# A change to a kernel

A Trainium2 kernel in Tile for eight cores. Each change is traced through the code before it is run; then its result is given, and at the end why.

## The inputs

From the reference program:

~~~python
kernel_name = 'mk_adaln_d1_jaxref_r4_de4731'
~~~

The reference program's inputs, by name, type and shape, before any split over the cores:

~~~text
L0_attn_x: bfloat16 [4, 1024, 512]
L0_attn_qn_g: bfloat16 [512]
L0_attn_qn_b: bfloat16 [512]
L0_attn_kvn_g: bfloat16 [512]
L0_attn_kvn_b: bfloat16 [512]
L0_attn_Wq: bfloat16 [512, 512]
L0_attn_bq: bfloat16 [512]
L0_attn_Wkv: bfloat16 [512, 1024]
L0_attn_bkv: bfloat16 [1024]
L0_attn_Wo: bfloat16 [512, 512]
L0_attn_bo: bfloat16 [512]
L0_attn_ln_g: bfloat16 [32]
L0_attn_ln_b: bfloat16 [32]
L0_ffn_w_gate: bfloat16 [2048, 512]
L0_ffn_w_up: bfloat16 [2048, 512]
L0_ffn_w_down: bfloat16 [512, 2048]
L0_c: bfloat16 [4, 512]
L0_wmod: bfloat16 [512, 3072]
~~~

## The kernel

This version passes the check below.

~~~python
from contextlib import ExitStack
import numpy as np
import ml_dtypes
import concourse.bass as bass
from concourse import mybir
from concourse.libnrt import (
    TRN2_NUM_CORES_PER_NODE,
    PhysicalAddress,
    get_dma_mask_from_physical,
    logical_to_physical_core_id,
)
from concourse.kernels.custom_comms.operand import DstId, remote_transfer
BF = mybir.dt.bfloat16
F32 = mybir.dt.float32
I32 = mybir.dt.int32
ALU = mybir.AluOpType
AF = mybir.ActivationFunctionType
ET = mybir.EngineType
ALL = [list(range(8))]
NODE = TRN2_NUM_CORES_PER_NODE
SHIFT = 36.0
GOOD = 8 * 8192 - 0.5
SCALE = 32.0 ** -0.5
def input_shard_spec():
    b = ("core_a", "core_b")
    e = ("core_a", "core_b", "hbm")
    return {
        "L0_attn_x": (b, None, None),
        "L0_ffn_w_gate": (e, None),
        "L0_ffn_w_up": (e, None),
        "L0_ffn_w_down": (None, e),
    }
def _tables():
    bf = ml_dtypes.bfloat16
    f = np.float32
    ident = np.eye(128, dtype=f)
    blk = np.kron(np.eye(4, dtype=f), np.ones((32, 32), f))
    cen = ident - blk / 32.0
    rot = np.zeros((128, 128), f)
    for i in range(64):
        rot[2 * i, 2 * i + 1] = -1.0
        rot[2 * i + 1, 2 * i] = 1.0
    cr = cen @ rot
    sel = np.kron(np.eye(4, dtype=f), np.ones((32, 1), f))
    selb = np.zeros((128, 512), f)
    for h in range(64):
        selb[h, 32 * (h % 16):32 * (h % 16) + 32] = 1.0
    consts = np.concatenate([ident, cen.T, cr.T, sel, selb], axis=1).astype(bf)
    freq = (np.arange(0, 32, 2, dtype=f) / f(32)) * np.log(f(30000.0)).astype(f)
    trig, mask = [], []
    for p in range(2):
        pos = (2 * np.arange(512) + p).astype(f)
        ang = (pos[:, None] * freq[None, :]).astype(f).astype(np.float64)
        ang = np.tile(np.repeat(ang, 2, axis=1), (1, 4)).T
        k = np.arange(128)[:, None]
        q = np.arange(128)[None, :]
        own = (k <= q).astype(f)
        oth = (k <= q).astype(f) if p == 1 else (k < q).astype(f)
        trig.append(np.concatenate([np.cos(ang), np.sin(ang)], axis=1))
        mask.append(np.concatenate([own, oth], axis=1))
    core = np.zeros((8, 4, 132), f)
    for r in range(8):
        core[r, r // 2, 0:128] = 1.0
        core[r, :, 128] = 0.25 if r in (0, 1, 6, 7) else 0.0
        core[r, :, 129] = 1.0 if r in (4, 5) else 0.0
    return consts, np.concatenate(trig, axis=0).astype(f), np.concatenate(mask, axis=0).astype(bf), core.reshape(32, 132)
def _phys(arm, rank):
    me = arm.logical
    return logical_to_physical_core_id(me - me % 8 + rank, arm.node_id_4, trn_type="TRN2")
def _send(cc, arm, rank, sem, src, dst):
    pd = _phys(arm, rank)
    mask = get_dma_mask_from_physical(arm.pa.phys, pd)
    pa = PhysicalAddress.from_phys(pd)
    cc.remote_dma_fused([remote_transfer(
        dst_ids=[DstId(rid=pa.rid, pnc=pa.pnc)], dma_engine_mask=mask,
        remote_sem=sem.sem, src=src, dst=dst)])
def _nmask(arm, src_rank, dst_rank):
    return bin(get_dma_mask_from_physical(_phys(arm, src_rank), _phys(arm, dst_rank))).count("1")
def kernel(tc, ins, outs):
    nc = tc.nc
    I = {k[3:]: v[:] for k, v in ins.items()}
    PE, V, S, G, SY = nc.tensor, nc.vector, nc.scalar, nc.gpsimd, nc.sync
    consts_np, trig_np, mask_np, core_np = _tables()
    d_const = nc.inline_tensor(consts_np, name="tab_const")
    d_trig = nc.inline_tensor(trig_np, name="tab_trig")
    d_mask = nc.inline_tensor(mask_np, name="tab_mask")
    d_core = nc.inline_tensor(core_np, name="tab_core")
    pid = nc.sync.partition_id()
    par = pid % 2
    PSUM = bass.MemoryType.PSUM
    with ExitStack() as es:
        pool = es.enter_context(tc.sbuf_pool(name="sb", bufs=1))
        wk = es.enter_context(tc.sbuf_pool(name="wk", bufs=2))
        psa = es.enter_context(tc.tile_pool(name="psa", bufs=3, space=PSUM))
        psv = es.enter_context(tc.tile_pool(name="psv", bufs=1, space=PSUM))
        pss = es.enter_context(tc.tile_pool(name="pss", bufs=2, space=PSUM))
        def sb(name, shape, dt=BF):
            return pool.tile(shape, dt, name=name)
        def pA(shape=(128, 512), dt=F32):
            return psa.tile(list(shape), dt, name="pa", tag="pa")
        def pS(shape=(128, 2, 512), dt=F32):
            return pss.tile(list(shape), dt, name="ps", tag="ps")
        x_sb = sb("x_sb", [128, 4, 512])
        rows = sb("rows", [40, 128])
        cst = sb("cst", [128, 900])
        trig = sb("trig", [128, 2, 512], F32)
        mtab = sb("mtab", [128, 2, 128])
        wm = sb("wm", [128, 4, 1024])
        wms = sb("wms", [128, 4, 256])
        core = sb("core", [4, 132], F32)
        wq = sb("wq", [128, 4, 512])
        wkk = sb("wkk", [128, 4, 512])
        wv = sb("wv", [128, 4, 512])
        wo = sb("wo", [128, 4, 512])
        wgu = sb("wgu", [128, 2, 2, 512])
        wg, wu = wgu[:, 0], wgu[:, 1]
        wd = sb("wd", [128, 4, 256])
        brow = sb("brow", [1, 1024])
        mine = sb("mine", [128, 3072])
        ev = [sb(f"ev{i}", [128, 8, 1024]) for i in range(3)]
        KV = 4 * 256 + 2 * 528
        kv = [sb(f"kv{f}", [128, KV]) for f in range(2)]
        kvr = [sb(f"kvr{f}", [128, KV]) for f in range(2)]
        fl_s = sb("fl_s", [1, 16], F32)
        fl_r = sb("fl_r", [1, 8, 16], F32)
        mm_s = sb("mm_s", [4, 2, 256])
        mm_r = sb("mm_r", [4, 8, 2, 256])
        ys = nc.dram_tensor("ys_gather", [4, 4, 128, 2, 512], BF, kind="Internal")
        ys2 = nc.dram_tensor("ys_again", [4, 4, 128, 2, 512], BF, kind="Internal")
        cc = es.enter_context(tc.collective(
            replica_groups=ALL, shared_outs=[*[e[:] for e in ev], *[k[:] for k in kvr], mm_r[:], fl_r[:], ys[:], ys2[:]], sems=12))
        with tc.manual_schedule(engines={ET.PE, ET.Activation, ET.DVE, ET.SP}):
            def v4(ap):
                return ap.rearrange("(k p) -> k p", p=128)
            G.dma_start(out=rows[0:16, :], in_=I["c"].rearrange("b (k p) -> (b k) p", p=128))
            SY.dma_start(out=cst[:], in_=d_const[:, :])
            wmv = I["wmod"].rearrange("(k p) n -> p k n", p=128)
            SY.dma_start(out=wm[:, :, 512:1024], in_=wmv[:, :, 512:1024])
            SY.dma_start(out=core[:], in_=d_core[bass.ds(pid * 4, 4), :])
            SY.dma_start(out=x_sb[:], in_=I["attn_x"][0].rearrange("(j p two) d -> p j (two d)", j=4, two=2)[:, :, bass.ds(par * 512, 512)])
            SY.dma_start(out=wm[:, :, 0:512], in_=wmv[:, :, 0:512])
            wkvv = I["attn_Wkv"].rearrange("(k p) n -> p k n", p=128)
            for i, n in enumerate(["attn_qn_g", "attn_qn_b", "attn_kvn_g", "attn_kvn_b", "attn_bq"]):
                G.dma_start(out=rows[16 + 4 * i:20 + 4 * i, :], in_=v4(I[n]))
            G.dma_start(out=rows[36:40, :], in_=v4(I["attn_bkv"][0:512]))
            lnrow = sb("lnrow", [2, 128])
            for i, n in enumerate(["attn_ln_g", "attn_ln_b"]):
                G.dma_start(out=lnrow[i:i + 1, :].rearrange("o (a d) -> o a d", a=4), in_=I[n].unsqueeze(0).unsqueeze(0).to_broadcast([1, 4, 32]))
            SY.dma_start(out=wg, in_=I["ffn_w_gate"].rearrange("(h p) d -> p h d", p=128))
            SY.dma_start(out=wu, in_=I["ffn_w_up"].rearrange("(h p) d -> p h d", p=128))
            SY.dma_start(out=wkk[:], in_=wkvv[:, :, 0:512])
            SY.dma_start(out=wd[:], in_=I["ffn_w_down"].rearrange("(k p) n -> p k n", p=128))
            SY.dma_start(out=wq[:], in_=I["attn_Wq"].rearrange("(k p) n -> p k n", p=128))
            SY.dma_start(out=trig[:], in_=d_trig[bass.ds(par * 128, 128), :].rearrange("p (c t) -> p c t", c=2))
            SY.dma_start(out=wv[:], in_=wkvv[:, :, 512:1024])
            SY.dma_start(out=wms[:], in_=wmv[:, :, bass.ds(pid * 256 + 1024, 256)])
            SY.dma_start(out=mtab[:], in_=d_mask[bass.ds(par * 128, 128), :].rearrange("p (c t) -> p c t", c=2))
            G.dma_start(out=brow[:, 0:512], in_=I["attn_bkv"][512:1024].unsqueeze(0))
            G.dma_start(out=brow[:, 512:1024], in_=I["attn_bo"].unsqueeze(0))
            SY.dma_start(out=wo[:], in_=I["attn_Wo"].rearrange("(k p) n -> p k n", p=128))
            ident = cst[:, 0:128]
            cenT = cst[:, 128:256]
            crT = cst[:, 256:384]
            sel = cst[:, 384:388]
            selb = cst[0:64, 388:900]
            ones_r = sb("ones_r", [1, 128])
            V.memset(ones_r[:], 1.0)
            for f in range(2):
                V.memset(kv[f][:, 1024:KV].rearrange("p (j h e) -> p j h e", j=2, h=16)[:, :, :, 32:33], 1.0)
            st1 = sb("st1", [128, 4, 2], F32)
            st2 = sb("st2", [128, 4, 2], F32)
            h_sb = sb("h_sb", [128, 4, 512])
            hnT = sb("hnT", [128, 4, 512])
            ca1 = sb("ca1", [128, 512])
            sa = sb("sa", [128, 512])
            c16 = sb("c16", [128, 16], F32)
            s_hi = sb("s_hi", [128, 4, 4])
            s_lo = sb("s_lo", [128, 4, 4])
            sbb = sb("sbb", [128, 4, 128])
            onehot = sb("onehot", [4, 128])
            nshift = sb("nshift", [128, 1], F32)
            V.memset(nshift[:], -SHIFT)
            ones_c = sb("ones_c", [128, 1], F32)
            V.memset(ones_c[:], 1.0)
            ones_cb = sb("ones_cb", [128, 1])
            V.memset(ones_cb[:], 1.0)
            V.memset(fl_s[:], 0.0)
            def stats(j, src, st):
                bs = wk.tile([128, 6], F32, name="bs")
                V.bn_stats(out=bs[:], in_=src[:, j, :])
                V.bn_aggr(out=st[:, j, :], in_=bs[:])
            def rsq_steps(v, y, t, it=2):
                V.tensor_scalar(out=t[:].bitcast(I32), in0=v.bitcast(I32), scalar1=1, scalar2=None, op0=ALU.logical_shift_right)
                yield
                V.tensor_scalar(out=y[:].bitcast(I32), in0=t[:].bitcast(I32), scalar1=-1.0, scalar2=float(0x5F3759DF), op0=ALU.mult, op1=ALU.add)
                yield
                for _ in range(it):
                    V.tensor_tensor(out=t[:], in0=y[:], in1=y[:], op=ALU.mult)
                    yield
                    V.scalar_tensor_tensor(out=t[:], in0=t[:], scalar=-0.5, in1=v, op0=ALU.mult, op1=ALU.mult)
                    yield
                    V.scalar_tensor_tensor(out=y[:], in0=t[:], scalar=1.5, in1=y[:], op0=ALU.add, op1=ALU.mult)
                    yield
            def run(*gens):
                gens = list(gens)
                while gens:
                    for g in list(gens):
                        try:
                            next(g)
                        except StopIteration:
                            gens.remove(g)
            def chain(*gens):
                for g in gens:
                    yield from g
            def rstd4(st, nm):
                v = wk.tile([128, 4], F32, name="rsv")
                y, t = sb("rs_y" + nm, [128, 4], F32), sb("rs_t" + nm, [128, 4], F32)
                V.tensor_scalar(out=v[:], in0=st[:, :, 1], scalar1=1e-5, scalar2=0.0, op0=ALU.add, op1=ALU.add)
                return y, rsq_steps(v[:], y, t)
            pc = pA((128, 16), BF)
            PE.transpose(pc[:], rows[0:16, :], ident[0:16, 0:16])
            pob = pA((128, 4), F32)
            ohc = sb("ohc", [128, 4], F32)
            V.tensor_copy(out=c16[:], in_=pc[:])
            th = sb("th", [128, 16], F32)
            S.activation(out=th[:], in_=c16[:], func=AF.Tanh, scale=0.5)
            V.tensor_copy(out=onehot[:], in_=core[:, 0:128])
            PE.matmul(pob[:], lhsT=onehot[:], rhs=ident[0:4, 0:4], start=True, stop=True)
            sl = sb("sl", [128, 16], F32)
            sown = sb("sown", [128, 4, 4], F32)
            sown1 = sb("sown1", [128, 4], F32)
            shv = s_hi[:].rearrange("p k b -> p b k")
            V.scalar_tensor_tensor(out=sl[:], in0=th[:], scalar=1.0, in1=c16[:], op0=ALU.add, op1=ALU.mult)
            V.tensor_copy(out=ohc[:], in_=pob[:])
            V.tensor_scalar(out=shv, in0=sl[:].rearrange("p (b k) -> p b k", b=4), scalar1=0.5, scalar2=0.0, op0=ALU.mult, op1=ALU.add)
            stats(0, x_sb, st1)
            V.tensor_tensor(out=sown[:], in0=s_hi[:], in1=ohc[:].unsqueeze(1).to_broadcast([128, 4, 4]), op=ALU.mult)
            V.reduce_sum(out=sown1[:], in_=sown[:], axis=mybir.AxisListType.X)
            V.tensor_copy(out=sbb[:], in_=sown1[:].unsqueeze(2).to_broadcast([128, 4, 128]))
            for j in range(1, 4):
                stats(j, x_sb, st1)
            r1, g1 = rstd4(st1, "a")
            run(g1)
            V.scalar_tensor_tensor(out=s_lo[:].rearrange("p k b -> p b k"), in0=sl[:].rearrange("p (b k) -> p b k", b=4), scalar=0.5, in1=shv, op0=ALU.mult, op1=ALU.subtract)
            for m, dst in ((1, ca1), (0, sa)):
                p = pA()
                for k in range(4):
                    PE.matmul(p[:], lhsT=sbb[:, k, :], rhs=wm[:, k, 512 * m:512 * m + 512], start=k == 0, stop=k == 3)
                if m == 1:
                    S.add(out=dst[:], in_=p[:], add=1.0)
                else:
                    S.copy(out=dst[:], in_=p[:])
            for j in (3, 0, 1, 2):
                V.tensor_scalar(out=h_sb[:, j], in0=x_sb[:, j], scalar1=st1[:, j, 0:1], scalar2=r1[:, j:j + 1], op0=ALU.subtract, op1=ALU.mult)
            G.tensor_tensor(out=h_sb[:, 3], in0=h_sb[:, 3], in1=ca1[:], op=ALU.mult)
            G.tensor_tensor(out=h_sb[:, 3], in0=h_sb[:, 3], in1=sa[:], op=ALU.add)
            colt = sb("colt", [128, 26], F32)
            pc = pA((128, 48), BF)
            PE.transpose(pc[:, 0:40], rows[0:40, :], ident[0:40, 0:40])
            PE.transpose(pc[:, 40:42], lnrow[:], ident[0:2, 0:2])
            V.tensor_copy(out=colt[:], in_=pc[:, 16:42])
            qg, qb, kg, kb = (colt[:, 4 * i:4 * i + 4] for i in range(4))
            lng, lnb = colt[:, 24:25], colt[:, 25:26]
            qkb = sb("qkb", [128, 2, 4])
            V.tensor_copy(out=qkb[:, 0], in_=qb)
            V.tensor_copy(out=qkb[:, 1], in_=kb)
            for h in range(2):
                pt = pA((128, 1024), BF)
                for n, w in enumerate((wg, wu)):
                    for k in range(4):
                        PE.transpose(pt[:, n * 512 + k * 128:n * 512 + k * 128 + 128], w[:, h, 128 * k:128 * k + 128], ident)
                S.copy(out=mine[:, 1024 * h:1024 * h + 1024], in_=pt[:])
            for j in range(4):
                if j < 3:
                    V.tensor_tensor(out=h_sb[:, j], in0=h_sb[:, j], in1=ca1[:], op=ALU.mult)
                    V.tensor_tensor(out=h_sb[:, j], in0=h_sb[:, j], in1=sa[:], op=ALU.add)
                stats(j, h_sb, st2)
            waits = []
            pt = pA((128, 1024), BF)
            for h in range(2):
                for k in range(4):
                    PE.transpose(pt[:, h * 512 + k * 128:h * 512 + k * 128 + 128], wd[:, k, 128 * h:128 * h + 128], ident)
            S.mul(out=mine[:, 2048:3072], in_=pt[:], mul=0.5)
            for i in range(3):
                n = cc.remote_dma_broadcast_einops(ev[i][:], mine[:, 1024 * i:1024 * i + 1024], remote_sem=cc.sems[7 + i], repeat="R p f -> S p R f")
                waits.append((cc.sems[7 + i], n, ev[i][:]))
            pb = pA((128, 8), F32)
            bqk = sb("bqk", [128, 8], F32)
            for g in range(4):
                for k in range(4):
                    PE.matmul(pb[:, 4 + g:5 + g], lhsT=wkk[:, k, 128 * g:128 * g + 128], rhs=qkb[:, 1, k:k + 1], start=k == 0, stop=k == 3)
            for k in range(4):
                G.tensor_scalar(out=wkk[:, k], in0=wkk[:, k], scalar1=kg[:, k:k + 1], scalar2=0.0, op0=ALU.mult, op1=ALU.add)
            for g in range(4):
                for k in range(4):
                    PE.matmul(pb[:, g:g + 1], lhsT=wq[:, k, 128 * g:128 * g + 128], rhs=qkb[:, 0, k:k + 1], start=k == 0, stop=k == 3)
            for k in range(4):
                G.tensor_scalar(out=wq[:, k], in0=wq[:, k], scalar1=qg[:, k:k + 1], scalar2=0.0, op0=ALU.mult, op1=ALU.add)
            bv2 = sb("bv2", [1, 512])
            def v_prep():
                pv = pA((1, 512), F32)
                for k in range(4):
                    PE.matmul(pv[:], lhsT=qkb[:, 1, k:k + 1], rhs=wv[:, k, :], start=k == 0, stop=False)
                PE.matmul(pv[:], lhsT=ones_r[:, 0:1], rhs=brow[:, 0:512], start=False, stop=True)
                S.copy(out=bv2[:], in_=pv[:])
                for k in range(4):
                    G.tensor_scalar(out=wv[:, k], in0=wv[:, k], scalar1=kg[:, k:k + 1], scalar2=0.0, op0=ALU.mult, op1=ALU.add)
            v_prep()
            if True:
                pm = pA((4, 256), F32)
                for i in range(8):
                    PE.matmul(pm[:], lhsT=(s_hi if i < 4 else s_lo)[:, i % 4, :], rhs=wms[:, i % 4, :], start=i == 0, stop=i == 7)
                m0 = wk.tile([4, 256], F32, name="xh")
                m1 = wk.tile([4, 256], F32, name="xh")
                m2 = wk.tile([4, 256], F32, name="m2", bufs=1)
                S.copy(out=m0[:], in_=pm[:])
            r2, g2_ = rstd4(st2, "b")
            run(g2_)
            for j in range(4):
                hn = wk.tile([128, 512], BF, name="hn")
                V.tensor_scalar(out=hn[:], in0=h_sb[:, j], scalar1=st2[:, j, 0:1], scalar2=r2[:, j:j + 1], op0=ALU.subtract, op1=ALU.mult)
                pt = pA((128, 4, 128), BF)
                for k in range(4):
                    PE.transpose(pt[:, k, :], hn[:, 128 * k:128 * k + 128], ident)
                S.copy(out=hnT[:, :, 128 * j:128 * j + 128], in_=pt[:])
            V.tensor_tensor(out=bqk[:], in0=pb[:], in1=colt[:, 16:24], op=ALU.add)
            ep = sb("ep", [128, 4], F32)
            V.tensor_tensor(out=ep[:], in0=st2[:, :, 0], in1=st2[:, :, 0], op=ALU.mult)
            V.tensor_tensor(out=ep[:], in0=ep[:], in1=st2[:, :, 1], op=ALU.add)
            V.tensor_scalar(out=ep[:], in0=ep[:], scalar1=1e-20, scalar2=512.0 * SCALE / 1e-5, op0=ALU.max, op1=ALU.mult)
            V.reciprocal(out=ep[:], in_=ep[:])
            def mod_dve():
                V.tensor_scalar(out=m1[:], in0=m0[:], scalar1=0.0, scalar2=2.0, op0=ALU.is_ge, op1=ALU.mult)
                V.scalar_tensor_tensor(out=m2[:], in0=m0[:], scalar=-1.0, in1=m0[:], op0=ALU.mult, op1=ALU.max)
                V.tensor_scalar(out=m2[:], in0=m2[:], scalar1=core[:, 128:129], scalar2=0.0, op0=ALU.max, op1=ALU.add)
                V.tensor_scalar(out=m1[:], in0=m1[:], scalar1=-1.0, scalar2=0.0, op0=ALU.add, op1=ALU.add)
                V.tensor_tensor(out=m0[:], in0=m1[:], in1=m2[:], op=ALU.mult)
                V.tensor_scalar(out=m0[:], in0=m0[:], scalar1=core[:, 129:130], scalar2=0.0, op0=ALU.add, op1=ALU.add)
                V.tensor_copy(out=mm_s[:, 0], in_=m0[:])
                V.tensor_tensor(out=mm_s[:, 1], in0=m0[:], in1=mm_s[:, 0], op=ALU.subtract)
                n0 = cc.remote_dma_broadcast_einops(mm_r[:].rearrange("p r c n -> p r (c n)"), mm_s[:].rearrange("p c n -> p (c n)"), remote_sem=cc.sems[0], repeat="R p f -> S p R f")
                waits.append((cc.sems[0], n0, mm_r[:]))
                yield
            run(mod_dve())
            qT = sb("qT", [128, 4, 512])
            kTv = [kv[f][:, 0:1024].rearrange("p (g t) -> p g t", g=4) for f in range(2)]
            vAv = [kv[f][:, 1024:KV].rearrange("p (j h e) -> p j h e", j=2, h=16) for f in range(2)]
            kTr = [kvr[f][:, 0:1024].rearrange("p (g t) -> p g t", g=4) for f in range(2)]
            vAr = [kvr[f][:, 1024:KV].rearrange("p (j h e) -> p j h e", j=2, h=16) for f in range(2)]
            Q = {}
            def proj(w, f):
                wt, off = (wkk, 4) if w == "k" else (wq, 0)
                t0 = 256 * f
                t1 = wk.tile([128, 4, 256], BF, name="t1")
                t2 = wk.tile([128, 4, 256], BF, name="t2")
                tr = [trig[:, c, t0:t0 + 256].unsqueeze(1).to_broadcast([128, 2, 256]) for c in range(2)]
                for gp in range(2):
                    pa = pA((128, 2, 256))
                    A = wk.tile([128, 2, 256], F32, name="Aqk", bufs=3)
                    for g in (2 * gp, 2 * gp + 1):
                        for k in range(4):
                            PE.matmul(pa[:, g % 2], lhsT=wt[:, k, 128 * g:128 * g + 128], rhs=hnT[:, k, t0:t0 + 256], start=k == 0, stop=k == 3)
                    for g in (2 * gp, 2 * gp + 1):
                        S.activation(out=A[:, g % 2], in_=pa[:, g % 2], func=AF.Identity, bias=bqk[:, off + g:off + g + 1])
                    G.tensor_tensor(out=t2[:, 2 * gp:2 * gp + 2], in0=A[:], in1=tr[1], op=ALU.mult)
                    V.tensor_tensor(out=t1[:, 2 * gp:2 * gp + 2], in0=A[:], in1=tr[0], op=ALU.mult)
                Q[w, f] = (t1, t2)
                yield
            def rot(w, f):
                t1, t2 = Q[w, f]
                pr = pS((128, 4, 256))
                if f == 0:
                    rc = wk.tile([128, 4, 256], F32, name="rc" + w, bufs=1)
                elif w == "k":
                    rc = wgu[:].rearrange("p a b d -> p (a b d)").bitcast(F32).rearrange("p (g t) -> p g t", g=4)
                else:
                    rc = wkk[:].rearrange("p a d -> p (a d)").bitcast(F32).rearrange("p (g t) -> p g t", g=4)
                sq = wk.tile([128, 4, 256], BF, name="sq" + w, bufs=1)
                for gp in range(2):
                    PE.matmul(pr[:, 2 * gp:2 * gp + 2], lhsT=cenT, rhs=t1[:, 2 * gp:2 * gp + 2], start=True, stop=False)
                    PE.matmul(pr[:, 2 * gp:2 * gp + 2], lhsT=crT, rhs=t2[:, 2 * gp:2 * gp + 2], start=False, stop=True)
                S.activation(out=sq[:], in_=pr[:], func=AF.Square)
                S.copy(out=rc[:], in_=pr[:])
                Q[w, f] = (rc, sq)
                yield
            def var(f):
                pq = pA((128, 2, 2, 16))
                vv = wk.tile([128, 2, 2, 16], F32, name="vv", bufs=1)
                for i, w in enumerate("kq"):
                    rc, sq = Q[w, f]
                    for j in range(2):
                        for g in range(4):
                            PE.matmul(pq[:, j, i, 4 * g:4 * g + 4], lhsT=sq[:, g, 128 * j:128 * j + 128], rhs=sel, start=True, stop=True)
                V.scalar_tensor_tensor(out=vv[:].rearrange("p j w h -> p j (w h)"), in0=pq[:].rearrange("p j w h -> p j (w h)"), scalar=1.0 / 32.0,
                                       in1=ep[:, 2 * f:2 * f + 2].unsqueeze(2).to_broadcast([128, 2, 32]), op0=ALU.mult, op1=ALU.add)
                y = wk.tile([128, 2, 2, 16], F32, name="rs_yqk", bufs=1)
                t = wk.tile([128, 2, 2, 16], F32, name="rs_tqk", bufs=1)
                yield from (rsq_steps(vv[:].rearrange("p j w h -> p (j w h)"), y[:].rearrange("p j w h -> p (j w h)"), t[:].rearrange("p j w h -> p (j w h)")))
                rr = wk.tile([128, 2, 2, 2, 16], BF, name="rr", bufs=1)
                V.tensor_copy(out=rr[:, :, :, 0, :], in_=y[:])
                V.tensor_tensor(out=rr[:, :, :, 1, :], in0=y[:], in1=rr[:, :, :, 0, :], op=ALU.subtract)
                Q["rr", f] = rr
                yield
            def bct(f):
                rr = Q["rr", f]
                prr = pA((64, 2, 128), BF)
                for j in range(2):
                    PE.transpose(prr[:, j, :], rr[:, j].rearrange("p w c h -> p (w c h)"), ident)
                rrT = wk.tile([64, 256], BF, name="rrT", bufs=1)
                V.tensor_copy(out=rrT[:], in_=prr[:].rearrange("h j t -> h (j t)"))
                Q["rrT", f] = rrT
                yield
            def scale(w, f):
                rrT, rc = Q["rrT", f], Q[w, f][0]
                o = 0 if w == "k" else 32
                t0 = 256 * f
                for gp in range(2):
                    pg = pA((128, 2, 256))
                    for g2 in range(2):
                        g = 2 * gp + g2
                        PE.matmul(pg[:, g2], lhsT=selb[o:o + 32, 128 * g:128 * g + 128], rhs=rrT[o:o + 32, :], start=True, stop=True, tile_position=(o, 0))
                    if w == "k":
                        V.scalar_tensor_tensor(out=kTv[f][:, 2 * gp:2 * gp + 2, :], in0=pg[:], scalar=lng, in1=rc[:, 2 * gp:2 * gp + 2], op0=ALU.mult, op1=ALU.mult)
                    else:
                        q_ = wk.tile([128, 2, 256], F32, name="Aqk", bufs=3)
                        V.scalar_tensor_tensor(out=q_[:], in0=pg[:], scalar=lng, in1=rc[:, 2 * gp:2 * gp + 2], op0=ALU.mult, op1=ALU.mult)
                        V.tensor_scalar(out=qT[:, 2 * gp:2 * gp + 2, t0:t0 + 256], in0=q_[:], scalar1=lnb, scalar2=0.0, op0=ALU.add, op1=ALU.add)
                    yield
            def v_gen(f):
                for j in range(2):
                    pa = pA()
                    for k in range(4):
                        PE.matmul(pa[:], lhsT=hnT[:, k, 256 * f + 128 * j:256 * f + 128 * j + 128], rhs=wv[:, k, :], start=k == 0, stop=False)
                    PE.matmul(pa[:], lhsT=ones_r[:], rhs=bv2[:], start=False, stop=True)
                    S.copy(out=vAv[f][:, j, :, 0:32], in_=pa[:].rearrange("p (h e) -> p h e", h=16))
                    yield
            def exchange(f):
                for arm in tc.SwitchCoreId([ET.Pool], n=NODE):
                    r = arm.logical % 8
                    _send(cc, arm, r ^ 1, cc.sems[1 + f], kv[f][:], kvr[f][:])
                    cc.wait_inc(cc.sems[1 + f], _nmask(arm, r ^ 1, r), acquire=[kvr[f][:]])
                yield
            ga = sb("ga", [128, 512], F32)
            gb = sb("gb", [128, 512], F32)
            cbsb = sb("cbsb", [128, 8], F32)
            x2 = sb("x2", [128, 4, 512], F32)
            def mod_rest():
                for s0, dst in ((0, ga), (6, gb)):
                    p = pA()
                    for c in range(2):
                        PE.matmul(p[:], lhsT=onehot[:], rhs=mm_r[:, s0:s0 + 2, c, :], start=c == 0, stop=c == 1)
                    S.copy(out=dst[:], in_=p[:])
                    yield
                pc = pA((128, 8))
                for i in range(8):
                    s0 = (4 if i < 4 else 2) + (i % 4) // 2
                    for c in range(2):
                        PE.matmul(pc[:, i:i + 1], lhsT=mm_r[:, s0, c, 128 * (i % 2):128 * (i % 2) + 128], rhs=onehot[:, 0:1], start=c == 0, stop=c == 1)
                V.tensor_copy(out=cbsb[:], in_=pc[:])
                yield
            lall = sb("lall", [128, 4, 2, 8], F32)
            h2T = h_sb
            def normalise(po, hh, atok, l):
                ao = wk.tile([128, 8, 33], F32, name="ao")
                V.tensor_copy(out=ao[:], in_=po[:])
                V.reciprocal(out=l, in_=ao[:, :, 32])
                V.tensor_tensor(out=atok[:, :, 2 * hh:2 * hh + 2, :].rearrange("p g r e -> p r g e"),
                                in0=ao[:, :, 0:32].rearrange("p (r g) e -> p r g e", r=2),
                                in1=l.rearrange("p (r g) -> p r g", r=2).unsqueeze(3).to_broadcast([128, 2, 4, 32]), op=ALU.mult)
            def out_proj(jq, atok):
                pt = pA((128, 4, 128), BF)
                for g in range(4):
                    PE.transpose(pt[:, g, :], atok[:, g].rearrange("p r e -> p (r e)"), ident)
                aT = wk.tile([128, 4, 128], BF, name="aT")
                V.tensor_copy(out=aT[:], in_=pt[:])
                yield
                yield
                pa = pA()
                for g in range(4):
                    PE.matmul(pa[:], lhsT=aT[:, g, :], rhs=wo[:, g, :], start=g == 0, stop=False)
                PE.matmul(pa[:], lhsT=ones_r[:], rhs=brow[:, 512:1024], start=False, stop=True)
                tf = wk.tile([128, 512], F32, name="Aqk", bufs=3)
                V.tensor_tensor(out=tf[:], in0=pa[:], in1=ga[:], op=ALU.mult)
                V.tensor_tensor(out=x2[:, jq], in0=tf[:], in1=x_sb[:, jq], op=ALU.add)
                yield jq
            def attn(jqs):
                units = [(jq, hh) for jq in jqs for hh in range(2)]
                state = {}
                todo = []
                def av(job):
                    jq, hh, n, n_kb, s, j, pt = job
                    if n == 0:
                        state["po"] = psv.tile([128, 8, 33], F32, name="po", tag="pv")
                    po = state["po"]
                    vt = (vAv, vAr)[s][j // 2]
                    for rr in range(2):
                        for g in range(4):
                            PE.matmul(po[:, rr * 4 + g, :], lhsT=pt[:, rr, g, :], rhs=vt[:, j % 2, 4 * g + 2 * hh + rr, :],
                                      start=n == 0 and rr == 0 and g == 0, stop=n == n_kb - 1 and rr == 1 and g == 3, skip_group_check=True)
                    if n == n_kb - 1:
                        if hh == 0:
                            state["atok"] = wk.tile([128, 4, 4, 32], BF, name="hn")
                        normalise(po, hh, state["atok"], lall[:, jq, hh, :])
                        if hh == 1:
                            state["out"] = out_proj(jq, state["atok"])
                masks = []
                def mask(pt, s):
                    pv_ = pt[:].rearrange("p r g q -> p (r g) q")
                    V.tensor_tensor(out=pv_, in0=pv_, in1=mtab[:, s, :].unsqueeze(1).to_broadcast([128, 8, 128]), op=ALU.mult)
                def out_step():
                    if "out" in state:
                        try:
                            return next(state["out"])
                        except StopIteration:
                            del state["out"]
                for jq, hh in units:
                    kbs = [(s, j) for j in range(jq, -1, -1) for s in (0, 1)]
                    for n, (s, j) in enumerate(kbs):
                        kt = (kTv, kTr)[s][j // 2]
                        ps = pS()
                        for g in range(4):
                            for rr in range(2):
                                r = 2 * hh + rr
                                PE.matmul(ps[:, rr, 128 * g:128 * g + 128], lhsT=kt[32 * r:32 * r + 32, g, 128 * (j % 2):128 * (j % 2) + 128],
                                          rhs=qT[32 * r:32 * r + 32, g, 128 * jq:128 * jq + 128], start=True, stop=True, tile_position=(32 * r, 0))
                        pt = wk.tile([128, 2, 4, 128], BF, name="pt", bufs=6)
                        S.activation(out=pt[:].rearrange("p r g q -> p r (g q)"), in_=ps[:], func=AF.Exp, scale=SCALE, bias=nshift[:])
                        if j == jq:
                            masks.append((pt, s))
                        todo.append((jq, hh, n, len(kbs), s, j, pt))
                        done = out_step()
                        if len(todo) > 3:
                            av(todo.pop(0))
                        while len(masks) > (1 if jq and j == jq else 0):
                            mask(*masks.pop(0))
                        yield done
                while masks:
                    mask(*masks.pop(0))
                while todo:
                    done = out_step()
                    av(todo.pop(0))
                    yield done
                while "out" in state:
                    yield out_step()
            def ln2(j):
                st = wk.tile([128, 2], F32, name="st3")
                bs = wk.tile([128, 6], F32, name="bs")
                V.bn_stats(out=bs[:], in_=x2[:, j])
                V.bn_aggr(out=st[:], in_=bs[:])
                yield
                v = wk.tile([128, 1], F32, name="rsv2")
                r, t = wk.tile([128, 1], F32, name="rs_y2"), wk.tile([128, 1], F32, name="rs_t2")
                V.tensor_scalar(out=v[:], in0=st[:, 1:2], scalar1=1e-5, scalar2=0.0, op0=ALU.add, op1=ALU.add)
                for i, _ in enumerate(rsq_steps(v[:], r, t)):
                    if i % 4 == 3:
                        yield
                xh = wk.tile([128, 512], BF, name="xh")
                V.tensor_scalar(out=xh[:], in0=x2[:, j], scalar1=st[:, 0:1], scalar2=r[:], op0=ALU.subtract, op1=ALU.mult)
                for _ in range((1, 2, 2, 8)[j]):
                    yield
                pt = pA((128, 4, 128), BF)
                for g in range(4):
                    PE.transpose(pt[:, g, :], xh[:, 128 * g:128 * g + 128], ident)
                for g in range(4):
                    V.tensor_scalar(out=h2T[:, g, 128 * j:128 * j + 128], in0=pt[:, g, :], scalar1=cbsb[:, g:g + 1], scalar2=cbsb[:, 4 + g:5 + g], op0=ALU.mult, op1=ALU.add)
                yield
            ov = outs[0][:].rearrange("b (j t) d -> j b (t d)", j=4)
            oi = outs[0][0].rearrange("(j p two) d -> j two p d", j=4, two=2)
            def store(jt, y):
                SY.dma_start(out=oi[jt, 0], in_=hnT[:, jt])
                SY.dma_start(out=oi[jt, 1], in_=y[jt, 0, :, 1, :])
                SY.dma_start(out=ov[jt, 1:4], in_=y[jt, 1:4].rearrange("b p two d -> b (p two d)"))
            def some(g, n):
                for _ in range(n):
                    try:
                        next(g)
                    except StopIteration:
                        return
                    yield
            def send_y(jt, sem):
                for arm in tc.SwitchCoreId([ET.Pool, ET.SP], n=NODE):
                    r = arm.logical % 8
                    if r:
                        _send(cc, arm, 0, cc.sems[sem], hnT[:, jt], ys[jt, r // 2, :, r % 2, :])
                    else:
                        cc.wait_inc(cc.sems[sem], sum(_nmask(arm, q, 0) for q in range(1, 8)), acquire=[ys[jt]])
                        store(jt, ys)
            gTv = wm[:].rearrange("p k (a t) -> p (k a) t", t=256)
            wide = {"on": False, "n": 0}
            def ffn(jt, send=True):
                gT = gTv[:, :, 128 * (jt % 2):128 * (jt % 2) + 128]
                pend = []
                def gate():
                    for u, tt, pp in pend:
                        V.scalar_tensor_tensor(out=tt[:], in0=tt[:], scalar=1.0, in1=pp[:, 0, :], op0=ALU.add, op1=ALU.mult)
                        V.tensor_tensor(out=gT[:, u:u + 2, :], in0=tt[:].rearrange("p (h t) -> p h t", h=2), in1=pp[:, 1, :].rearrange("p (h t) -> p h t", h=2), op=ALU.mult)
                    pend.clear()
                for u in range(0, 16, 2):
                    wide["n"] += 1
                    if wide["on"] and wide["n"] % 3:
                        pp = pS((128, 2, 256))
                    else:
                        pp = pA((128, 2, 256))
                    for q in range(2):
                        for i in range(2):
                            h, R = (u + i) // 8, (u + i) % 8
                            for k in range(4):
                                c0 = 512 * q + 128 * k
                                PE.matmul(pp[:, q, 128 * i:128 * i + 128], lhsT=ev[h][:, R, c0:c0 + 128], rhs=h2T[:, k, 128 * jt:128 * jt + 128], start=k == 0, stop=k == 3)
                        if not q:
                            gate()
                            yield 0.55, 0.13
                    tt = wk.tile([128, 256], BF, name="tt", bufs=3)
                    S.activation(out=tt[:], in_=pp[:, 0, :], func=AF.Tanh, scale=0.5)
                    pend.append((u, tt, pp))
                    yield 0.55, 0.13
                gate()
                pa = pA()
                for i in range(16):
                    h, R = i // 8, i % 8
                    PE.matmul(pa[:], lhsT=gT[:, i, :], rhs=ev[2][:, R, 512 * h:512 * h + 512], start=i == 0, stop=i == 15)
                    if i % 2 == 1 and i < 15:
                        yield 0.55, 0.0
                tf = wk.tile([128, 512], F32, name="Aqk", bufs=3)
                V.tensor_tensor(out=tf[:], in0=pa[:], in1=gb[:], op=ALU.mult)
                V.tensor_tensor(out=hnT[:, jt], in0=tf[:], in1=x2[:, jt], op=ALU.add)
                if send:
                    send_y(jt, 3 + jt)
                yield 0.55, 0.0
            run(chain(proj("k", 0), proj("q", 0), rot("k", 0), proj("k", 1), rot("q", 0), proj("q", 1)))
            for sem, n, ap in reversed(waits):
                cc.wait_inc(sem, n, acquire=[ap])
            run(var(0), chain(rot("k", 1), v_gen(0)))
            run(chain(rot("q", 1), bct(0), scale("k", 0)))
            run(exchange(0))
            run(var(1), scale("q", 0))
            att = attn((0, 1, 2, 3))
            fill = chain(v_gen(1), bct(1), scale("k", 1), exchange(1), mod_rest(), scale("q", 1))
            norms, ready = [], []
            t_pe = t_act = 0.0
            steps = 0
            live = True
            last = None
            def step(q):
                try:
                    return next(q[0])
                except StopIteration:
                    q.pop(0)
                    return None
            while live or norms or len(ready) > 1 or (ready and last is None):
                if live and (t_act <= t_pe + 0.9 or not ready):
                    try:
                        done = next(att)
                        t_pe = max(t_pe, t_act - 1.0) + 0.5
                        t_act = max(t_act, t_pe) + 1.0
                    except StopIteration:
                        live, done = False, None
                        okm = wk.tile([128, 64], BF, name="okm", bufs=1)
                        lf = lall[:].rearrange("p j h r -> p (j h r)")
                        V.tensor_scalar(out=okm[:], in0=lf, scalar1=1e-34, scalar2=1.0, op0=ALU.is_ge, op1=ALU.mult)
                        V.scalar_tensor_tensor(out=okm[:], in0=lf, scalar=1e30, in1=okm[:], op0=ALU.is_le, op1=ALU.mult)
                        wide["on"] = True
                    steps += 1
                    for _ in range(1):
                        if fill is not None and next(fill, "end") == "end":
                            fill = None
                    if done is not None:
                        norms.append((done, ln2(done)))
                    tick = True
                else:
                    tick = not live
                    if ready:
                        c = step(ready)
                        if c:
                            t_pe, t_act = t_pe + c[0], t_act + c[1]
                if tick and norms:
                    jt, g = norms[0]
                    if next(g, "end") == "end":
                        norms.pop(0)
                        ready.append(ffn(jt))
                        if jt == 3:
                            last = 3
            ffb = chain(*ready)
            run(some(ffb, 4))
            pf = psv.tile([1, 64], F32, name="pf", tag="pv")
            PE.matmul(pf[:], lhsT=ones_cb[:], rhs=okm[:], start=True, stop=True)
            V.reduce_sum(out=fl_s[:, 0:1], in_=pf[:], axis=mybir.AxisListType.X)
            nf = cc.remote_dma_broadcast_einops(fl_r[:], fl_s[:], remote_sem=cc.sems[10], repeat="R p f -> S p R f")
            cc.wait_inc(cc.sems[10], nf, acquire=[fl_r[:]])
            run(some(ffb, 8))
            ftot = wk.tile([1, 1], F32, name="ftot", bufs=1)
            fbad = wk.tile([1, 1], I32, name="fbad", bufs=1)
            V.reduce_sum(out=ftot[:], in_=fl_r[:, :, 0], axis=mybir.AxisListType.X)
            V.tensor_scalar(out=fbad[:], in0=ftot[:], scalar1=GOOD, scalar2=1.0, op0=ALU.is_lt, op1=ALU.mult)
            run(ffb)
            bad = nc.values_load(fbad[0:1, 0:1], min_val=0, max_val=1)
            with tc.If(bad != 0):
                mT = wk.tile([128, 2, 128], F32, name="Aqk", bufs=3)
                mneg = wk.tile([128, 2, 128], F32, name="Aqk", bufs=3)
                pm = pA((128, 2, 128), BF)
                for c in range(2):
                    PE.transpose(pm[:, c, :], mtab[:, c, :], ident)
                V.tensor_copy(out=mT[:], in_=pm[:])
                V.tensor_scalar(out=mneg[:], in0=mT[:], scalar1=1e30, scalar2=-1e30, op0=ALU.mult, op1=ALU.add)
                for jq in range(4):
                    kbs = [(c, j) for j in range(jq + 1) for c in (0, 1)]
                    w = 128 * len(kbs)
                    atok = wk.tile([128, 4, 4, 32], BF, name="hn")
                    for hh in range(2):
                        po = psv.tile([128, 8, 33], F32, name="po", tag="pv")
                        for i in range(8):
                            rr, g = i // 4, i % 4
                            r = 2 * hh + rr
                            ps = pS((128, 1024))
                            for n, (c, j) in enumerate(kbs):
                                kt = (kTv, kTr)[c][j // 2]
                                PE.matmul(ps[:, 128 * n:128 * n + 128], lhsT=qT[32 * r:32 * r + 32, g, 128 * jq:128 * jq + 128],
                                          rhs=kt[32 * r:32 * r + 32, g, 128 * (j % 2):128 * (j % 2) + 128], start=True, stop=True, tile_position=(32 * r, 0))
                            ss = wk.tile([128, 1024], F32, name="rck", bufs=1)
                            V.tensor_copy(out=ss[:, 0:w], in_=ps[:, 0:w])
                            dg = ss[:, w - 256:w].rearrange("p (c t) -> p c t", c=2)
                            V.tensor_tensor(out=dg, in0=dg, in1=mT[:], op=ALU.mult)
                            V.tensor_tensor(out=dg, in0=dg, in1=mneg[:], op=ALU.add)
                            mx = wk.tile([128, 1], F32, name="mx")
                            V.reduce_max(out=mx[:], in_=ss[:, 0:w], axis=mybir.AxisListType.X)
                            V.tensor_scalar(out=mx[:], in0=mx[:], scalar1=-SCALE, scalar2=0.0, op0=ALU.mult, op1=ALU.add)
                            pp = wk.tile([128, 1024], BF, name="pt", bufs=6)
                            S.activation(out=pp[:, 0:w], in_=ss[:, 0:w], func=AF.Exp, scale=SCALE, bias=mx[:])
                            pt_ = pA((128, 8, 128), BF)
                            for n in range(len(kbs)):
                                PE.transpose(pt_[:, n, :], pp[:, 128 * n:128 * n + 128], ident)
                            pT = wk.tile([128, 8, 128], BF, name="pt", bufs=6)
                            V.tensor_copy(out=pT[:, 0:len(kbs)], in_=pt_[:, 0:len(kbs)])
                            for n, (c, j) in enumerate(kbs):
                                PE.matmul(po[:, i, :], lhsT=pT[:, n, :], rhs=(vAv, vAr)[c][j // 2][:, j % 2, 4 * g + r, :],
                                          start=i == 0 and n == 0, stop=i == 7 and n == len(kbs) - 1, skip_group_check=True)
                        normalise(po, hh, atok, lall[:, jq, hh, :])
                    run(out_proj(jq, atok))
                for jt in range(4):
                    run(ln2(jt))
                    run(ffn(jt, send=False))
                for arm in tc.SwitchCoreId([ET.Pool, ET.SP], n=NODE):
                    r = arm.logical % 8
                    if r:
                        for jt in range(4):
                            _send(cc, arm, 0, cc.sems[11], hnT[:, jt], ys2[jt, r // 2, :, r % 2, :])
                    else:
                        cc.wait_inc(cc.sems[11], 4 * sum(_nmask(arm, q, 0) for q in range(1, 8)), acquire=[ys2[:]])
                        for jt in range(4):
                            store(jt, ys2)
~~~

## The check

Each version is built for the chip and then run in the instruction-level simulator with its race detector on. The run must end, and the outputs must be finite and agree with the reference within bounds. A version can fail by a data race, a semaphore race, a deadlock, NaN or inf, wrong values, a read of memory that it has not written, or a refusal by the build. The simulator fills memory that was never written with NaN and refuses most reads of bytes that still belong to an earlier tile. Tile gives a tile its slot at its first write; tiles of one tag take their slots in the order in which the code first writes them, while other ready work may be reordered; a deadlock over slots is found when the kernel is built.

## Change 1, to the kernel above

~~~diff
--- before.py
+++ after.py
@@ -419,6 +419,7 @@
                     for g2 in range(2):
                         g = 2 * gp + g2
                         PE.matmul(pg[:, g2], lhsT=selb[o:o + 32, 128 * g:128 * g + 128], rhs=rrT[o:o + 32, :], start=True, stop=True, tile_position=(o, 0))
+                    yield
                     if w == "k":
                         V.scalar_tensor_tensor(out=kTv[f][:, 2 * gp:2 * gp + 2, :], in0=pg[:], scalar=lng, in1=rc[:, 2 * gp:2 * gp + 2], op0=ALU.mult, op1=ALU.mult)
                     else:
@@ -479,6 +480,7 @@
                 for g in range(4):
                     PE.matmul(pa[:], lhsT=aT[:, g, :], rhs=wo[:, g, :], start=g == 0, stop=False)
                 PE.matmul(pa[:], lhsT=ones_r[:], rhs=brow[:, 512:1024], start=False, stop=True)
+                yield
                 tf = wk.tile([128, 512], F32, name="Aqk", bufs=3)
                 V.tensor_tensor(out=tf[:], in0=pa[:], in1=ga[:], op=ALU.mult)
                 V.tensor_tensor(out=x2[:, jq], in0=tf[:], in1=x_sb[:, jq], op=ALU.add)
@@ -661,7 +663,7 @@
                         V.scalar_tensor_tensor(out=okm[:], in0=lf, scalar=1e30, in1=okm[:], op0=ALU.is_le, op1=ALU.mult)
                         wide["on"] = True
                     steps += 1
-                    for _ in range(1):
+                    for _ in range(1 + steps % 2):
                         if fill is not None and next(fill, "end") == "end":
                             fill = None
                     if done is not None:
~~~

### Trace

1. Hunks in order.
 - `scale` gains a `yield` between the `pg` matmuls and the DVE read of `pg` (tag `pa`, 3 PSUM banks). `q_` (tag `Aqk`) is allocated after it.
 - `out_proj` gains a `yield` between the `wo`/`brow` matmuls into `pa` and the DVE pair that reads it and writes `x2[:, jq]`.
 - The driver advances `fill` by `1 + steps % 2` calls per attention step instead of 1.
 - No shape, index or semaphore changes.

2. Length of `fill`. Each `scale` now takes four calls.
 - Calls 1-2: `v_gen(1)`. Call 3: `bct(1)`.
 - Calls 4-7: k matmul, read, matmul, read. Call 8: `exchange(1)`.
 - Calls 9, 10, 11: `ga`, `gb`, `cbsb`.
 - Calls 12-15: q matmul, read, matmul, read. Call 16: end.

 `steps += 1` comes first, so step 1 makes two calls and step 2 one. Cumulative calls are 2, 3, 5, 6, 8, 9, 11, 12, 14, 15, 17 for steps 1 to 11. At step 11 the first call ends `fill`; the second is skipped by `if fill is not None`.

3. Does attention read something that `fill` has not yet written? `kbs` has 2(jq+1) entries, twice per jq, so jq 0 takes steps 1-4, jq 1 5-12, jq 2 13-24 and jq 3 25-40. The first use of `qT` columns 256 and up and of `kTv[1]` is step 13, and of `kTr[1]` step 14. The q write ends at call 15 (step 10), and the exchange is call 8 (step 5). With one call per step, call 15 would fall after step 13; `1 + steps % 2` is what restores the order. No `ready` entry exists before then, so every early trip is an attention step. The order holds.

4. Is the exchange still after its data? Call 7 writes the last half of `kTv[1]`, and calls 1-2 write `vAv[1]`. Call 8 then runs `_send(... kv[f][:], kvr[f][:])`, with `acquire=[kvr[f][:]]` before the first read. `cc.sems[2]` belongs to this exchange only, and its count is unchanged.

5. When does `out_proj(0)` run? `if len(todo) > 3` delays `av` by three, so job 4 is consumed at step 7, which sets `state["out"]`. `out_step()` precedes `av`, so step 8 transposes, 9 idles, 10 does the matmuls and 11 writes `x2`. `ga` is call 9 (step 6), before step 11. `ln2(0)` starts after step 11 and needs `cbsb` from call 11 (step 7). Both are written first.

6. Does the extra `yield` corrupt the `done` signal? It yields None, and the driver appends only under `if done is not None`; the next call yields `jq`. The tail `while "out" in state: yield out_step()` drains the longer generator. Job 12 replaces `state["out"]` at step 15, after the first generator has finished. None is lost.

7. Can three `pa` slots run out during `fill`? At step 9, call 14 writes a `pg`. At step 10, `out_proj` writes its `pa`, and call 15 reads `pg`. That is two live tiles, and no `ffn` exists yet. In step 4, call 6 leaves one `pg` over to step 5, where attention uses only `ps` and `pv`. In `run(var(1), scale("q", 0))`, `pq` is read within its own first step, so a held `pg` adds only one.

8. Can they run out later? `out_proj` holds one tile across its yield.
 - `ffn` holds at most one at each yield. Within a step it writes the next `pp` before `gate()` reads the previous one: two. Total three.
 - The down-projection tile is written after the closing `gate()`, so `ffn` then holds one.
 - `ln2` writes and reads its `pt` with no yield between: `ffn` 1 + `out_proj` 1 + `pt` 1 = three.
 - Only `norms[0]` and the first `ready` entry advance, and never within each other's step.

 Is a fourth tile ever needed? `scale` would supply it, but `fill` has ended by step 11, before any `ffn`. Slots come from a free pool, so `gate()` frees a slot for the next `pp` while `out_proj` keeps its own. The peak of three fits.

9. `Aqk` (three slots): `tf` and `q_` are written and consumed after the new yields, within one step. `rrT` has one slot, but `scale("q", 0)` is fully run before `bct(1)`. `atok` and `aT` are read before the new yield.

10. The tail and the fallback: `wide["on"]` is set after attention ends, so `ps` sharing meets no held `out_proj` tile. In the fallback `run(out_proj(jq, atok))` drains the extra yield with nothing interleaved.

11. Weighing: no fault was found. The riskiest new access is `pa` held by `out_proj` beside two `pp` tiles, closed by `gate()` sitting before the first `yield 0.55, 0.13`, with `bufs=3`. The next is `qT` at step 13, closed by `1 + steps % 2`. The forecast is a pass, the remaining doubt being the zero margin in `pa`.

Verdict before the run: it passes the check (chance of passing: 88 in 100).

### Result

The version passed the check.

## Why change 1 passed

A near version read memory that it had not written, or went out of bounds:

~~~text
concourse.bass_interp.WorkerFailure: Worker process crashed during simulation: 1 (exit code 1), 2 (exit code 1), 3 (exit code 1), 4 (exit code 1), 5 (exit code 1), 6 (exit code 1), 7 (exit code 1), 8 (exit code 1)
Worker 1 raised RuntimeError: Attempt to read data for sbuf tensor qT_438 (id: 80) accessed memory that's uninitialized
(The other workers' errors are in this exception's `raised`, and on stderr.)
~~~

From that version to this one:

~~~diff
--- before.py
+++ after.py
@@ -664,5 +664,5 @@
                         wide["on"] = True
                     steps += 1
-                    for _ in range(1):
+                    for _ in range(1 + steps % 2):
                         if fill is not None and next(fill, "end") == "end":
                             fill = None
~~~

The riskiest place is the order in which the code traces the second-half `qT` writes and the scores that read them. Each `scale` now takes four calls, so in `fill` the writes of `qT` columns 256 and up fall in calls 13 and 15, instead of 10 and 11.

The driver runs `next(att)` before `next(fill, "end")`. Attention reads those columns first at step 13, where jq = 2 begins after 4 + 8 steps. With `for _ in range(1)` only 12 calls precede that read. Call 13 comes later in the same step and call 15 in step 15, so the read has no earlier write of those bytes to depend on. That is the near version, and its message names `qT_438` as "uninitialized". The message does not name the matmul, but the jq = 2 scores are the only reads of `qT` that this code places before the writes of their bytes.

With `for _ in range(1 + steps % 2)`, steps 1 to 10 make 15 calls, so both writes are traced by step 10. The exchange is call 8 in step 5, and `mod_rest` ends with call 11 in step 7, both before their readers.

The deciding rule comes from the code and the message: bytes that a matmul such as the scores reads must be written by code traced before the read. The held `pa` tiles also fit: at most three are live, against `bufs=3`.

On a chip. No chip run of this version is shown, and a pass in the simulator leaves that open.

The trace in hindsight. The forecast was right. Step 3 decided it: it named `1 + steps % 2` as the line that restores the order and placed the dangerous read at step 13, as the near version's message for `qT` bears out. Its calls recount correctly, and so do its steps for `qT` and `kTv[1]`.

Step 5 is false in "`ln2(0)` starts after step 11": `norms.append((done, ln2(done)))` is followed by `if tick and norms` in the same iteration, so it starts within step 11. It still follows the `x2` write, and `cbsb` is ready at step 7.

The pass settles the doubt in step 11 over "the zero margin in `pa`" for the build; the count in step 8 of three live tiles stands.

To carry over. When a yield is added to a generator that a driver interleaves with its consumer, recount the calls up to each producer's last write against the step of the consumer's first read, and check that the driver's call rate still puts the write first.
